# Full-height contraction in the attention context product, with the spare row of the value and key tiles zeroed at start-up

A Trainium2 kernel in raw Bass, reviewed for correctness before it was run.

## The reference

~~~python
import numpy as np
import jax
import jax.numpy as jnp
def _softmax(x, axis=-1):
    return jax.nn.softmax(x, axis=axis)
def _gelu(x):
    return jax.nn.gelu(x, approximate=True)
def _silu(x):
    return jax.nn.silu(x)
def _sigmoid(x):
    return jax.nn.sigmoid(x)
def _layernorm(x, axis=-1, eps=1e-05):
    m = jnp.mean(x, axis=axis, keepdims=True)
    v = jnp.var(x, axis=axis, keepdims=True)
    return (x - m) / jnp.sqrt(v + eps)
def _scatter_add(tgt, idx, src, axis=0):
    return tgt.at[idx].add(src)
def _segment_sum(src, seg, n):
    return jax.ops.segment_sum(src, seg, n)
kernel_name = 'mk_audio_tower_d1_tok_audfeat512_r4_466a31'
def setup_inputs(seed: int=0):
    np.random.seed(seed)
    _w = jnp.asarray
    def _rec_inputs():
        import jax
        import jax.numpy as jnp
        _rk = jax.random.key(seed)
        x = -0.000392918 + 0.999932 * jax.random.normal(jax.random.fold_in(_rk, 1), (8, 750, 128), jnp.float32)
        return x
    x = _rec_inputs()
    def _L0_tok_setup():
        import jax, jax.numpy as jnp
        import numpy as np
        B, T, C, H = (16, 512, 128, 512)
        FACTOR = 2
        def _warp(X, new_lens, new_T):
            cs = jnp.cumsum(new_lens, axis=1)
            grid = jnp.arange(new_T, dtype=X.dtype)
            P = jnp.maximum(cs[:, :, None] - grid[None, None, :], 0.0)
            Pm1 = jnp.pad(P, ((0, 0), (1, 0), (0, 0)))[:, :-1, :]
            shiftc = lambda A: jnp.pad(A, ((0, 0), (0, 0), (0, 1)))[:, :, 1:]
            Wt = -Pm1 + shiftc(Pm1) + P - shiftc(P)
            interp_weights = jnp.swapaxes(Wt, 1, 2)
            Xnew = interp_weights @ X
            return (Xnew, interp_weights)
        key = jax.random.key(seed)
        ks = jax.random.split(key, 7)
        w = lambda k, shape, fan_in: jax.random.normal(k, shape, jnp.float32) / np.sqrt(fan_in)
        return {'features': jax.random.normal(ks[0], (B, T, C), jnp.float32), 'W1': w(ks[1], (C, H), C), 'b1': jnp.zeros((H,), jnp.float32), 'W2': w(ks[2], (H, H), H), 'b2': jnp.zeros((H,), jnp.float32), 'W3': w(ks[3], (H, 1), H), 'b3': jnp.zeros((1,), jnp.float32)}
    _L0_tok_all = _L0_tok_setup()
    _L0_tok_in = {k: v for k, v in _L0_tok_all.items() if k in ('W1', 'b1', 'W2', 'b2', 'W3', 'b3')}
    del _L0_tok_all
    def _L0_attn_setup():
        import jax, jax.numpy as jnp
        import numpy as np
        DIM = 128
        H = 8
        C = 64
        HID = H * C
        NMEM = H
        def _rmsnorm_seq(x, w):
            n = jnp.sqrt(jnp.sum(x * x, axis=2, keepdims=True))
            return x / jnp.maximum(n, 1e-12) * w * jnp.asarray(DIM ** 0.5, x.dtype)
        key = jax.random.key(seed)
        ks = jax.random.split(key, 7)
        b, n = (4, 1024)
        x = jax.random.normal(ks[0], (b, n, DIM), dtype=jnp.float32)
        norm_w = jnp.ones((1, 1, DIM), dtype=jnp.float32)
        w_qkv = jax.random.normal(ks[1], (DIM, 3 * HID), dtype=jnp.float32) / np.sqrt(DIM)
        mem_kv = jax.random.normal(ks[2], (2, H, C, NMEM), dtype=jnp.float32)
        w_out = jax.random.normal(ks[3], (HID, DIM), dtype=jnp.float32) / np.sqrt(HID)
        b_out = jax.random.normal(ks[4], (DIM,), dtype=jnp.float32) * 0.01
        out_norm_w = jnp.ones((1, 1, DIM), dtype=jnp.float32)
        return {'x': x, 'norm_w': norm_w, 'w_qkv': w_qkv, 'mem_kv': mem_kv, 'w_out': w_out, 'b_out': b_out, 'out_norm_w': out_norm_w}
    _L0_attn_all = _L0_attn_setup()
    _L0_attn_in = {k: v for k, v in _L0_attn_all.items() if k in ('norm_w', 'w_qkv', 'mem_kv', 'w_out', 'b_out', 'out_norm_w')}
    del _L0_attn_all
    def _L0_ffn_setup():
        import jax, jax.numpy as jnp
        import numpy as np
        CAPACITY_FACTOR = 1.2
        key = jax.random.key(seed)
        k1, k2, k3 = jax.random.split(key, 3)
        B, S, D, E = (8, 1024, 128, 16)
        x = jax.random.normal(k1, (B, S, D), dtype=jnp.float32)
        switch_w = jax.random.normal(k2, (E, D), dtype=jnp.float32) * 0.02
        switch_b = jnp.zeros((E,), dtype=jnp.float32)
        expert_w = jax.random.normal(k3, (E, D, D), dtype=jnp.float32) * 0.02
        expert_b = jnp.zeros((E, D), dtype=jnp.float32)
        return {'x': x, 'switch_w': switch_w, 'switch_b': switch_b, 'expert_w': expert_w, 'expert_b': expert_b}
    _L0_ffn_all = _L0_ffn_setup()
    _L0_ffn_in = {k: v for k, v in _L0_ffn_all.items() if k in ('switch_w', 'switch_b', 'expert_w', 'expert_b')}
    del _L0_ffn_all
    return {'x': x, 'L0_tok_W1': _L0_tok_in['W1'], 'L0_tok_b1': _L0_tok_in['b1'], 'L0_tok_W2': _L0_tok_in['W2'], 'L0_tok_b2': _L0_tok_in['b2'], 'L0_tok_W3': _L0_tok_in['W3'], 'L0_tok_b3': _L0_tok_in['b3'], 'L0_attn_norm_w': _L0_attn_in['norm_w'], 'L0_attn_w_qkv': _L0_attn_in['w_qkv'], 'L0_attn_mem_kv': _L0_attn_in['mem_kv'], 'L0_attn_w_out': _L0_attn_in['w_out'], 'L0_attn_b_out': _L0_attn_in['b_out'], 'L0_attn_out_norm_w': _L0_attn_in['out_norm_w'], 'L0_ffn_switch_w': _L0_ffn_in['switch_w'], 'L0_ffn_switch_b': _L0_ffn_in['switch_b'], 'L0_ffn_expert_w': _L0_ffn_in['expert_w'], 'L0_ffn_expert_b': _L0_ffn_in['expert_b']}
def reference(x, L0_tok_W1, L0_tok_b1, L0_tok_W2, L0_tok_b2, L0_tok_W3, L0_tok_b3, L0_attn_norm_w, L0_attn_w_qkv, L0_attn_mem_kv, L0_attn_w_out, L0_attn_b_out, L0_attn_out_norm_w, L0_ffn_switch_w, L0_ffn_switch_b, L0_ffn_expert_w, L0_ffn_expert_b):
    import jax
    import jax.numpy as jnp
    def _L0_tok_ref(features, W1, b1, W2, b2, W3, b3):
        import jax, jax.numpy as jnp
        import numpy as np
        B, T, C, H = (16, 512, 128, 512)
        FACTOR = 2
        def _warp(X, new_lens, new_T):
            cs = jnp.cumsum(new_lens, axis=1)
            grid = jnp.arange(new_T, dtype=X.dtype)
            P = jnp.maximum(cs[:, :, None] - grid[None, None, :], 0.0)
            Pm1 = jnp.pad(P, ((0, 0), (1, 0), (0, 0)))[:, :-1, :]
            shiftc = lambda A: jnp.pad(A, ((0, 0), (0, 0), (0, 1)))[:, :, 1:]
            Wt = -Pm1 + shiftc(Pm1) + P - shiftc(P)
            interp_weights = jnp.swapaxes(Wt, 1, 2)
            Xnew = interp_weights @ X
            return (Xnew, interp_weights)
        Bq, Tq, Cq = features.shape
        h = jax.nn.gelu(features @ W1 + b1, approximate=False)
        h = jax.nn.gelu(h @ W2 + b2, approximate=False)
        new_lens = jax.nn.sigmoid((h @ W3 + b3)[..., 0])
        new_lens = new_lens / jnp.sum(new_lens, axis=1, keepdims=True) * (Tq / FACTOR)
        new_T = Tq // FACTOR
        Xnew, _ = _warp(features, new_lens, new_T)
        return Xnew
    def _L0_attn_ref(x, norm_w, w_qkv, mem_kv, w_out, b_out, out_norm_w):
        import jax, jax.numpy as jnp
        import numpy as np
        DIM = 128
        H = 8
        C = 64
        HID = H * C
        NMEM = H
        def _rmsnorm_seq(x, w):
            n = jnp.sqrt(jnp.sum(x * x, axis=2, keepdims=True))
            return x / jnp.maximum(n, 1e-12) * w * jnp.asarray(DIM ** 0.5, x.dtype)
        b, n, _ = x.shape
        scale = jnp.asarray(C ** (-0.5), x.dtype)
        xn = _rmsnorm_seq(x, norm_w)
        qkv = xn @ w_qkv
        q, k, v = jnp.split(qkv, 3, axis=2)
        def to_heads(t):
            return t.reshape(b, n, H, C).transpose(0, 2, 3, 1)
        q, k, v = map(to_heads, (q, k, v))
        mk = jnp.broadcast_to(mem_kv[0], (b, H, C, NMEM))
        mv = jnp.broadcast_to(mem_kv[1], (b, H, C, NMEM))
        k = jnp.concatenate([mk, k], axis=-1)
        v = jnp.concatenate([mv, v], axis=-1)
        q = jax.nn.softmax(q, axis=-2) * scale
        k = jax.nn.softmax(k, axis=-1)
        context = jnp.einsum('bhdn,bhen->bhde', k, v)
        out = jnp.einsum('bhde,bhdn->bhen', context, q)
        out = out.transpose(0, 3, 1, 2).reshape(b, n, HID)
        out = out @ w_out + b_out
        return _rmsnorm_seq(out, out_norm_w)
    def _L0_ffn_ref(x, switch_w, switch_b, expert_w, expert_b):
        import jax, jax.numpy as jnp
        import numpy as np
        CAPACITY_FACTOR = 1.2
        B, S, D = x.shape
        E = switch_w.shape[0]
        N = B * S
        xf = x.reshape(N, D)
        logits = xf @ switch_w.T + switch_b
        probs = jax.nn.softmax(logits, axis=-1)
        route_probs = jnp.max(probs, axis=-1)
        routes = jnp.argmax(probs, axis=-1)
        oh = jax.nn.one_hot(routes, E, dtype=jnp.int32)
        pos = jnp.take_along_axis(jnp.cumsum(oh, axis=0), routes[:, None], axis=1)[:, 0] - 1
        capacity = int(CAPACITY_FACTOR * N / E)
        keep = pos < capacity
        buf = jnp.zeros((E, capacity, D), dtype=xf.dtype).at[routes, pos].set(xf)
        y = jnp.einsum('ecd,efd->ecf', buf, expert_w) + expert_b[:, None, :]
        gathered = y[routes, jnp.minimum(pos, capacity - 1)]
        out = jnp.where(keep[:, None], gathered, xf) * route_probs[:, None]
        return out.reshape(B, S, D)
    h = _L0_tok_ref(x, L0_tok_W1, L0_tok_b1, L0_tok_W2, L0_tok_b2, L0_tok_W3, L0_tok_b3)
    h = h + _L0_attn_ref(_layernorm(h, axis=-1), L0_attn_norm_w, L0_attn_w_qkv, L0_attn_mem_kv, L0_attn_w_out, L0_attn_b_out, L0_attn_out_norm_w)
    h = h + _L0_ffn_ref(_layernorm(h, axis=-1), L0_ffn_switch_w, L0_ffn_switch_b, L0_ffn_expert_w, L0_ffn_expert_b)
    return h
_drawn_inputs = setup_inputs
def setup_inputs(seed=0):
    import zlib
    import numpy as np
    out = dict(_drawn_inputs(seed))
    spreads = {'L0_tok_b1': (0.0, 0.1),
     'L0_tok_b2': (0.0, 0.1),
     'L0_attn_norm_w': (1.0, 0.2),
     'L0_attn_out_norm_w': (1.0, 0.2),
     'L0_ffn_switch_b': (0.0, 0.1),
     'L0_ffn_expert_b': (0.0, 0.8)}
    factors = {'L0_ffn_expert_w': 4.549}
    for name, (base, spread) in spreads.items():
        noise = np.random.default_rng([zlib.crc32(name.encode()), seed]).standard_normal(out[name].shape)
        drawn = base * np.exp(spread * noise) if base else spread * noise
        out[name] = jnp.asarray(drawn.astype(out[name].dtype))
    for name, factor in factors.items():
        out[name] = (out[name] * factor).astype(out[name].dtype)
    return out
~~~

## The kernel before

This version passed the check below.

Parts that the change does not touch are left out, as marked.

~~~python
from contextlib import ExitStack
import numpy as np
import concourse.bass as bass
from concourse import mybir
F32 = mybir.dt.float32
F32R = mybir.dt.float32r
BF16 = mybir.dt.bfloat16
U32 = mybir.dt.uint32
I32 = mybir.dt.int32
ALU = mybir.AluOpType
ACT = mybir.ActivationFunctionType
AX = mybir.AxisListType
class Counted:
    def __init__(self, sem, per):
        self.sem, self.per = sem, per
    def count(self, b, k):
        return b * self.per + k
def after(eng, counted, b, k):
    eng.wait_ge(counted.sem, counted.count(b, k))
def audio_tower(nc, x, W1, b1, W2, b2, W3, b3, norm_w, w_qkv, mem_kv, w_out, b_out, out_norm_w,
                switch_w, switch_b, expert_w, expert_b, out):
    B, T, C = x.shape
    H = W1.shape[1]
    G = T // 2
    TP = 125
    TJ, GJ = T // TP, G // TP
    HK = H // 128
    HALF = T // 2
    HP = HALF + 1
    HEADS, D = mem_kv.shape[1], mem_kv.shape[2]
    NM = mem_kv.shape[3]
    HID = HEADS * D
    PAIRS = HID // 128
    NK = G + NM
    KEYS = [slice(a, min(a + 128, NK)) for a in range(0, NK, 128)]
    TOKS = [slice(a, min(a + 128, G)) for a in range(0, G, 128)]
    KJ = len(KEYS)
    MEM = G - TOKS[-1].start
    E = switch_w.shape[0]
    CAP = int(1.2 * B * G / E)
    SLOT_ROWS = B - 2
    N = SLOT_ROWS * G
    TS = 120
    ROOM = 2 * TS
    SLOTS = E * ROOM
    EPS = 1e-5
    ROOT_C = float(C) ** 0.5
    LAST = B - 1
    PRIOR = B - 2
    RING = 6
    with ExitStack() as ctx:
        def sb(name, shape, dt=F32):
            return ctx.enter_context(nc.sbuf_tensor(name, shape, dt))
        def counted(name, per):
            return Counted(ctx.enter_context(nc.semaphore(name)), per)
        def sem(name):
            return ctx.enter_context(nc.semaphore(name))
        slot_x = nc.dram_tensor("slot_x", [SLOTS + N, C], F32, kind="Internal").ap()
        slot_y = nc.dram_tensor("slot_y", [SLOTS, C], F32, kind="Internal").ap()
        psA = [ctx.enter_context(nc.psum_tensor(f"psA{i}", [128, 512], F32)) for i in range(2)]
        psB = [ctx.enter_context(nc.psum_tensor(f"psB{i}", [128, 512], F32)) for i in range(2)]
        psC = [ctx.enter_context(nc.psum_tensor(f"psC{i}", [128, 512], F32)) for i in range(4)]
# ... lines 63 to 110 left out
        A = sb("A", [TP, TJ, G])
# ... lines 112 to 117 left out
        xh = sb("xh", [C, G + 1], F32R); xl = sb("xl", [C, G + 1], F32R)
        v = sb("v", [128, KJ, HID])
        qm = sb("qm", [TP, GJ, HEADS])
        qa = sb("qa", [128, GJ, HID])
# ... lines 122 to 128 left out
        rk = sb("rk", [128, PAIRS])
        kT = sb("kT", [128, KJ, HID])
        qT = sb("qT", [128, GJ, PAIRS, TP])
        cbd = sb("cbd", [128, PAIRS, 128])
# ... lines 133 to 168 left out
        GR = GJ * C
# ... lines 170 to 180 left out
        rmw = osq
        ohT = {PRIOR: neg_g[0:E, :], LAST: kT[0:E, 0, 0:G]}
        s_w1 = sem("s_w1"); s_b1 = sem("s_b1"); s_w2 = sem("s_w2"); s_w3 = sem("s_w3")
        s_wr = sem("s_wr")
        s_ident = sem("s_ident")
        s_const = sem("s_const")
        s_csel = sem("s_csel")
        s_prep = sem("s_prep")
# ... lines 189 to 226 left out
        ROW_ORDER = [0, PRIOR, 1, 2, 3, LAST, 4, 5]
# ... lines 228 to 277 left out
        def _(sp):
            WIDE = TP // 16 * 16
# ... lines 280 to 304 left out
                             (onr[:], out_norm_w.rearrange("a b c -> (a b c)").partition_broadcast(TP)),
                             (ebs[:], expert_b), (swf[:], switch_w), (swbr[:], switch_b.partition_broadcast(TP)),
                             (ewf[:], expert_w.rearrange("e f d -> f e d"))):
                sp.dma_start(dst, src, allow_slow_non_contiguous=True).then_inc(s_wr, 16)
            sp.wait_ge(s_zero, 2)
            for i in range(2):
                rows = SLOTS // 2
                sp.dma_start(slot_x[i * rows:(i + 1) * rows].rearrange("(p r) c -> p r c", p=TS), zero).then_inc(s_zfill, 16)
            sp.wait_ge(s_zfill, 32)
            sp.dma_start(ebr[:].rearrange("p e c -> p (e c)"),
                         expert_b.rearrange("e c -> (e c)").partition_broadcast(128)).then_inc(s_eb, 16)
            for b in range(2, B):
                load_tokens(b, b - 1)
                load_next_tokens(b, b - 1)
            after(sp, c_sct, SLOT_ROWS - 1, 48)
            after(sp, c_z, LAST, TJ)
            for i in range(2):
                part = slot_x[i * 8 * ROOM:(i + 1) * 8 * ROOM].rearrange("(e s) c -> s e c", s=ROOM)
                sp.dma_start(sx_a[:, 8 * i:8 * i + 8, :], part[0:TS]).then_inc(s_sx[i], 16)
                sp.dma_start(sx_b[:, 8 * i:8 * i + 8, :], part[TS:ROOM]).then_inc(s_sx[i], 16)
            for i in range(4):
                part = slot_y[i * 4 * ROOM:(i + 1) * 4 * ROOM].rearrange("(e s) c -> s e c", s=ROOM)
                sp.wait_ge(s_ya, 2 * (i + 1))
                sp.dma_start(part[0:TS], ya[:, 4 * i:4 * i + 4, :]).then_inc(s_yst, 16)
                sp.wait_ge(s_yb, 2 * (i + 1))
                sp.dma_start(part[TS:ROOM], yb[:, 4 * i:4 * i + 4, :]).then_inc(s_yst, 16)
            for n, b in enumerate(ROW_ORDER):
                sp.wait_ge(s_res, n + 1)
                sp.dma_start(out[b].rearrange("(j p) c -> p j c", p=TP), yg[b]).then_inc(s_out, 16)
            sp.wait_ge(s_out, 16 * B)
        @block.gpsimd
        def _(pool):
            pool.memset(ident[:], 0.0).then_inc(s_csel, 1)
            pool.wait_ge(s_csel, 1)
            pool.affine_select(out=ident[:], in_=ident[:], compare_op=ALU.not_equal, fill=1.0, base=0,
                               pattern=[[-1, 128]], channel_multiplier=1).then_inc(s_ident, 1)
            pool.memset(xTh[:, :, HALF:HP].bitcast(F32), 0.0).then_inc(s_const, 1)
            pool.memset(xTl[:, :, HALF:HP].bitcast(F32), 0.0).then_inc(s_const, 1)
            pool.memset(xs[:, 0, :], 0.0).then_inc(s_zero, 1)
            pool.memset(ebr[:], 0.0).then_inc(s_zero, 1)
            pool.memset(ones[:], 1.0).then_inc(s_csel, 1)
            pool.memset(ones_b[:], 1.0).then_inc(s_csel, 1)
            pool.wait_ge(s_csel, 3)
            pool.affine_select(out=tri[:], in_=ones[0:TP, 0:TP], compare_op=ALU.is_ge, fill=0.0, base=-1,
                               pattern=[[1, TP]], channel_multiplier=-1).then_inc(s_const, 1)
            pool.affine_select(out=tri_b[:], in_=ones_b[:], compare_op=ALU.is_ge, fill=0.0, base=0,
                               pattern=[[1, TP]], channel_multiplier=-1).then_inc(s_const, 1)
            pool.iota(neg_g[:], pattern=[[-1, G]], base=0, channel_multiplier=0,
                      allow_small_or_imprecise_dtypes=True).then_inc(s_const, 1)
            pool.iota(rank[:], pattern=[[-1, E]], base=E, channel_multiplier=0,
                      allow_small_or_imprecise_dtypes=True).then_inc(s_const, 1)
            pool.iota(tok[:], pattern=[[TP, GJ]], base=SLOTS, channel_multiplier=1,
                      allow_small_or_imprecise_dtypes=True).then_inc(s_const, 1)
            pool.iota(rank_e[:], pattern=[[0, 1]], base=E, channel_multiplier=-1,
                      allow_small_or_imprecise_dtypes=True).then_inc(s_const, 1)
            pool.memset(p_half, 0.5).then_inc(s_const, 1)
            pool.memset(m_half, -0.5).then_inc(s_const, 1)
            pool.memset(euler[:], float(np.e)).then_inc(s_const, 1)
            pool.memset(sx[:], 0.0).then_inc(s_const, 1)
            pool.memset(parts[:], 1.0 / G).then_inc(s_const, 1)
            pool.memset(cbd[:], 0.0).then_inc(s_const, 1)
            pool.memset(cnt[:], 0.0).then_inc(s_const, 1)
            pool.memset(xh[:, G:G + 1].bitcast(F32), 0.0).then_inc(s_const, 1)
            pool.memset(xl[:, G:G + 1].bitcast(F32), 0.0).then_inc(s_const, 1)
            pool.wait_ge(s_const, N_CONST)
            def differences(b, prev):
                after(pool, c_x, b, 32)
                after(pool, c_xs, b, 16)
                if prev is not None:
                    after(pool, c_warp, prev, 1)
                pool.tensor_tensor(dx[:, 0:TJ - 1, :], xt[:, 0:TJ - 1, :], xt[:, 1:TJ, :], ALU.subtract)
                pool.tensor_tensor(dx[:, TJ - 1, :], xt[:, TJ - 1, :], xs[:, 0, :], ALU.subtract).then_inc(c_dx.sem, 1)
            def sigmoid_pow(b, prev):
                after(pool, c_nz, b, 1)
                if prev is not None:
                    after(pool, c_s, prev, 1)
                pool.tensor_tensor(sg[:, 1], euler[:], sg[:, 0], ALU.pow).then_inc(c_sig.sem, 1)
            def norm1(b, prev):
                after(pool, c_var, b, 2)
                if prev is not None:
                    after(pool, c_sc, prev, 4)
                pool.tensor_tensor(rs1[:, 2:4], rs1[:, 0:2], half[:], ALU.pow).then_inc(c_rs1.sem, 1)
            def norm2(b, prev):
                after(pool, c_ss, b, 3)
                if prev is not None:
                    after(pool, c_ro, prev, 1)
                pool.tensor_tensor(rs2[:, 0], ss[:], p_half, ALU.pow).then_inc(c_rs2.sem, 1)
            def norm3(b, prev):
                after(pool, c_var2, b, 1)
                if prev is not None:
                    after(pool, c_xf, prev, 1)
                pool.tensor_tensor(rs3[:, 1], rs3[:, 0], m_half, ALU.pow).then_inc(c_rs3.sem, 1)
            def counts(b, prev):
                if prev is not None:
                    after(pool, c_cnt, prev, 4)
                    after(pool, c_pos, prev, 1)
                pool.tensor_copy(cnt[:, 0, :], cnt[:, GJ, :]).then_inc(c_cnt.sem, 1)
                after(pool, c_oh, b, 1)
                for j in range(GJ):
                    after(pool, c_cnt, b, j + 1)
                    pool.tensor_tensor(cnt[:, j + 1, :], cnt[:, j, :], oh[:, j, :], ALU.add).then_inc(c_cnt.sem, 1)
            def scatter(b, prev):
                pool.wait_ge(s_zfill, 32)
                after(pool, c_pp, b, 2)
                after(pool, c_rm, b, 1)
                if prev is not None:
                    after(pool, c_sct, prev, 48)
                    after(pool, c_idx, prev, 9)
                after(pool, c_keep, b, 1)
                pool.tensor_scalar(place[:, 0], rm[:], -float(ROOM), float(SLOTS - 1), ALU.mult, ALU.add).then_inc(c_idx.sem, 1)
                after(pool, c_idx, b, 1)
                pool.tensor_tensor(place[:, 1], place[:, 0], pos[:], ALU.add).then_inc(c_idx.sem, 1)
                after(pool, c_idx, b, 2)
                pool.tensor_tensor(place[:, 2], place[:, 1], tok[:], ALU.subtract).then_inc(c_idx.sem, 1)
                after(pool, c_idx, b, 3)
                pool.tensor_tensor(place[:, 3], place[:, 2], keep[:], ALU.mult).then_inc(c_idx.sem, 1)
                after(pool, c_idx, b, 4)
                pool.tensor_tensor(place[:, 4], place[:, 3], tok[:], ALU.add).then_inc(c_idx.sem, 1)
                after(pool, c_idx, b, 5)
                pool.tensor_copy(idx_s[:], place[:, 4]).then_inc(c_idx.sem, 1)
                pool.tensor_scalar(place[:, 2], place[:, 4], float(SLOTS - 1), None, ALU.min).then_inc(c_idx.sem, 1)
                pool.tensor_scalar(tok[:], tok[:], float(G), None, ALU.add).then_inc(c_idx.sem, 1)
                after(pool, c_idx, b, 8)
# ... lines 428 to 451 left out
            def ending():
# ... lines 453 to 464 left out
                for b in range(1, SLOT_ROWS):
                    fetch(b)
            pipeline(pool, step, ending, lambda: pool.wait_ge(s_const, N_CONST))
        @block.scalar
        def _(act):
# ... lines 470 to 488 left out
                if prev is not None:
                    after(act, c_xn, prev, 1)
                    after(act, c_hres, prev, 1)
                copy(h[:].rearrange("p j c -> p (j c)"), bank_warp(b)[0:TP, 0:GJ * C]).then_inc(c_h.sem, 1)
            def xn_hi(b, prev):
                after(act, c_xnt, b, 1)
                if prev is not None:
                    after(act, c_k, prev, 4)
                copy(xh[:, 0:G], bank_xn(b)[:, 0:G]).then_inc(c_xh.sem, 1)
            def take_v(b, prev, j):
                after(act, c_v, b, j + 1)
                if prev is not None:
                    after(act, c_ctx, prev, 1)
                n = TOKS[j].stop - TOKS[j].start
                copy(v[0:n, j, :], bank_vq(b, j)[0:n, :]).then_inc(c_vc.sem, 1)
            def query_exp(b, j):
                after(act, c_qs, b, j + 1)
                nc.scalar.activation(q[:, j, :], q[:, j, :], ACT.Exp).then_inc(c_qe.sem, 1)
            def key_exp(b, prev, p):
                after(act, c_km, b, p + 1)
                if prev is not None and p == 0:
                    after(act, c_kt, prev, KJ)
                    after(act, c_rk, prev, 1)
                nc.scalar.activation(ek[:, p, :], bank_k(b, p)[:, 0:NK], ACT.Exp, bias=nkm[:, p:p + 1],
                                     accum_out=ksum[:, p:p + 1]).then_inc(c_ke.sem, 1)
            def route_exp(b, prev):
                after(act, c_ls, b, 1)
                nc.scalar.activation(le[:].rearrange("p j e -> p (j e)"), le[:].rearrange("p j e -> p (j e)"),
                                     ACT.Exp).then_inc(c_le.sem, 1)
            def take_kt(b, prev, j):
                after(act, c_kt, b, j + 1)
                if prev is not None:
                    after(act, c_ctx, prev, 1)
                n = KEYS[j].stop - KEYS[j].start
                copy(kT[0:n, j, :], psC[j][0:n, :]).then_inc(c_kta.sem, 1)
            def take_qt(b, prev, j):
                after(act, c_qt, b, j + 1)
                if prev is not None:
                    after(act, c_fin, prev, 1)
                copy(qT[:, j, :, :].rearrange("p a t -> p (a t)"), psC[j][:, 0:PAIRS * TP]).then_inc(c_qtc.sem, 1)
            def take_ctx(b, prev):
                after(act, c_ctx, b, 1)
                if prev is not None:
                    after(act, c_m, prev, 1)
                copy(cbd[D:128, :, D:128], psC[0][D:128, :].rearrange("p (a d) -> p a d", a=PAIRS)[:, :, D:128]).then_inc(c_cba.sem, 1)
                if ends(b):
                    copy(cbd[0:D, :, 0:D], psC[0][0:D, :].rearrange("p (a d) -> p a d", a=PAIRS)[:, :, 0:D]).then_inc(c_cbd.sem, 1)
            def take_xft(b, prev):
                after(act, c_xft, b, 1)
                if prev is not None:
                    after(act, c_lg, prev, 1)
                copy(xf_turned(b), bank_xf(b)[:, 0:G]).then_inc(c_xfc.sem, 1)
            def setup():
                act.wait_ge(s_prept, 1)
                copy(mvT[:], psC[0][0:NM, 0:HID]).then_inc(s_prepc, 1)
                act.wait_ge(s_prept, 2)
                copy(swT[:], psC[1][:, 0:E]).then_inc(s_prepc, 1)
                for i in range(4):
                    act.wait_ge(s_prept, 3 + i)
                    copy(ewT[:, 4 * i:4 * i + 4, :], psC[2 + i % 2][:].rearrange("p (e f) -> p e f", e=4)).then_inc(s_prepc, 1)
                act.wait_ge(s_prepc, 1)
                act.dma_start(v[MEM:MEM + NM, KJ - 1, :], mvT[:]).then_inc(s_mem, 16)
            def x_hi_next(m):
                if has_next(m):
                    for i in range(2):
                        x_hi(m + 1, m, i)
            def take_tokens(p):
                act.wait_ge(s_ext, p + 1)
                if p == 0:
                    after(act, c_h1l, LAST, 2)
                if p >= 2:
                    act.wait_ge(s_ey, p - 1)
                copy(sxT[:, p % 2, :], psA[0][:, 0:2 * ROOM]).then_inc(s_exc, 1)
            def take_outputs(p):
                if p == 0:
                    after(act, c_h1l, LAST, 2)
                    after(act, c_warp, LAST, 1)
                act.wait_ge(s_ey, p + 1)
                pair = slice(2 * p, 2 * p + 2)
                ps = psB[p % 2][0:TS, :].rearrange("p (e c) -> p e c", c=C)
                copy(ya[:, pair, :], ps[:, 0:2, :]).then_inc(s_ya, 1)
                copy(yb[:, pair, :], ps[:, 2:4, :]).then_inc(s_yb, 1)
            def step(m, f, k, r):
                if m is not None:
                    gelu1(m, before(m), 0, 0)
                    gelu1(m, before(m), 0, 1)
                if f is not None:
                    gelu2(f, 5)
                if k is not None:
                    take_kt(k, before(k), 0)
                if m is not None:
                    gelu1(m, before(m), 0, 2)
                if k is not None:
                    take_kt(k, before(k), 1)
                if m is not None:
                    gelu1(m, before(m), 0, 3)
                if k is not None:
                    take_kt(k, before(k), 2)
                if m is not None:
                    gelu1(m, before(m), 1, 0)
                if m is not None:
                    gelu1(m, before(m), 1, 1)
                if k is not None:
                    for j in range(GJ):
                        take_qt(k, before(k), j)
                    take_ctx(k, before(k))
                if m is not None:
                    gelu1(m, before(m), 1, 2)
                    gelu1(m, before(m), 1, 3)
                    gelu2(m, 0)
                if f is not None:
                    take_h(f, before(f))
                if m is not None:
                    gelu2(m, 1)
                    gelu2(m, 2)
                if f is not None:
                    xn_hi(f, before(f))
                    for j in range(GJ):
                        take_v(f, before(f), j)
                if m is not None:
                    gelu2(m, 3)
                if f is not None:
                    query_exp(f, 0)
# ... lines 612 to 626 left out
            def ending():
                f, k = LAST, PRIOR
                gelu2(f, 5)
                for j in range(KJ):
                    take_kt(k, before(k), j)
                take_ctx(k, before(k))
# ... lines 633 to 651 left out
                take_tokens(3)
                for j in range(KJ):
                    take_kt(f, k, j)
                take_outputs(3)
# ... lines 656 to 677 left out
        def _(pe):
            mm = nc.tensor.matmul
            def split(ps, wh, wl, mh, ml):
                mm(ps, wh, ml, start=True, stop=False)
                mm(ps, wl, mh, start=False, stop=False)
                return mm(ps, wh, mh, start=False, stop=True)
            def x_transposed(b, prev, i, k):
                after(pe, c_x, b, 32)
# ... lines 686 to 701 left out
            def layer2(b, prev, j):
# ... lines 703 to 711 left out
                for k in range(HK):
                    hi, lo = h1h[:, k, i, cols], h1l[:, k, i, cols]
                    mm(ps, lo, W2h[:, k, :], start=k == 0, stop=False)
                    mm(ps, hi, W2l[:, k, :], start=False, stop=False)
                    last = mm(ps, hi, W2h[:, k, :], start=False, stop=k == HK - 1)
                last.then_inc(c_l2.sem, 1)
            def sums(b, prev):
# ... lines 719 to 722 left out
                if prev is not None:
                    after(pe, c_ke, prev, PAIRS)
                mm(psC[3][0:TP, 0:1], tri[:], pre[:, TJ - 1:TJ], start=True, stop=True)
                mm(psC[3][0:TP, 1:2], parts[:], pre[:, TJ - 1:TJ], start=True, stop=True).then_inc(c_cs.sem, 1)
            def warp(b, prev):
                after(pe, c_clip, b, 1)
# ... lines 729 to 734 left out
                for g in range(GJ):
                    for j in range(TJ):
                        last = mm(bank_warp(b)[0:TP, g * C:(g + 1) * C], A[:, j, g * TP:(g + 1) * TP], dx[:, j, :],
                                  start=j == 0, stop=j == TJ - 1)
                last.then_inc(c_warp.sem, 1)
# ... lines 740 to 749 left out
            def values(b, prev, j):
                after(pe, c_xl, b, 1)
                if prev is None:
                    pe.wait_ge(s_prep, N_PREP)
                if j == 0 and row_is(b, LAST):
                    after(pe, c_qtc, prev, 3)
                elif j == 0:
                    after(pe, c_h, b, 1)
                elif j == 1:
                    after(pe, c_csn, b, 1)
                elif row_is(b, LAST):
                    after(pe, c_ms, prev, 1)
                elif prev is not None:
                    after(pe, c_o, prev, 1)
                cols, w = TOKS[j], slice(2 * HID, 3 * HID)
                ps = bank_vq(b, j)[0:cols.stop - cols.start, :]
                split(ps, xh[:, cols], xl[:, cols], Wqh[:, w], Wql[:, w]).then_inc(c_v.sem, 1)
            def queries(b, prev, j):
                after(pe, c_vc, b, j + 1)
                ps = bank_vq(b, j)[0:TP, :]
                cols, w = slice(j * TP, (j + 1) * TP), slice(0, HID)
                split(ps, xh[:, cols], xl[:, cols], Wqh[:, w], Wql[:, w]).then_inc(c_q.sem, 1)
            def keys(b, prev, p):
                if p >= 1:
                    after(pe, c_qs, b, p)
                else:
                    after(pe, c_xl, b, 1)
                if row_is(b, LAST) and p == 0:
                    after(pe, c_o, b - 1, 1)
                bank = bank_k(b, p)
                w = slice(HID + p * 128, HID + (p + 1) * 128)
                split(bank[:, 0:G + 1], Wqh[:, w], Wql[:, w], xh[:], xl[:])
                mm(bank[:, G:NK], ident[:], mkv[:, 0, p, :], start=True, stop=True).then_inc(c_k.sem, 1)
            def k_transposed(b, prev, j):
                after(pe, c_ke, b, 4)
                if j == 1 and prev is not None and not row_is(b, LAST):
                    after(pe, c_pp, prev, 1)
                n = KEYS[j].stop - KEYS[j].start
                for p in range(PAIRS):
                    last = nc.tensor.transpose(psC[j][0:n, p * 128:(p + 1) * 128], ek[:, p, KEYS[j]], ident[:])
                last.then_inc(c_kt.sem, 1)
            def q_transposed(b, prev, j):
                after(pe, c_qn, b, 1)
                after(pe, c_kta, b, j + 1)
                if ends(b) and j == 0:
                    after(pe, c_cba, b, 1)
                    after(pe, c_cbd, b, 1)
                for p in range(PAIRS):
                    last = nc.tensor.transpose(psC[j][:, p * TP:(p + 1) * TP], q[:, j, p * 128:(p + 1) * 128],
                                               ident[0:TP, 0:TP])
                last.then_inc(c_qt.sem, 1)
            def context(b, prev):
                after(pe, c_vc, b, KJ)
                after(pe, c_kta, b, KJ)
                if prev is None:
                    pe.wait_ge(s_mem, 16)
                if not ends(b):
                    after(pe, c_qtc, b, 1)
                for p in range(PAIRS):
                    d = slice(p * 128, (p + 1) * 128)
                    for j in range(KJ):
                        n = KEYS[j].stop - KEYS[j].start
                        last = mm(psC[0][:, d], v[0:n, j, d], kT[0:n, j, d], start=j == 0, stop=j == KJ - 1)
                last.then_inc(c_ctx.sem, 1)
            def fold(b, prev):
                after(pe, c_cba, b, 1)
                after(pe, c_cbd, b, 1)
                after(pe, c_qtc, b, 2)
                for p in range(PAIRS):
                    last = mm(psC[1][:, p * C:(p + 1) * C], cbd[:, p, :], wo[:, p, :], start=True, stop=True)
                last.then_inc(c_m.sem, 1)
            def attend(b, prev):
                after(pe, c_ms, b, 1)
                after(pe, c_qtc, b, 3)
                for j in range(GJ):
                    for p in range(PAIRS):
                        last = mm(psC[0][0:TP, j * C:(j + 1) * C], qT[:, j, p, :], m[:, p, :], start=p == 0, stop=p == PAIRS - 1)
                last.then_inc(c_fin.sem, 1)
            def xf_transposed(b, m):
                after(pe, c_xf, b, 1)
                if m is not None:
                    after(pe, c_g1, m, 8)
                if row_is(b, LAST):
                    after(pe, c_qtc, b, 3)
                if row_is(b, PRIOR):
                    after(pe, c_xl, LAST, 1)
                for j in range(GJ):
                    last = nc.tensor.transpose(bank_xf(b)[:, j * TP:(j + 1) * TP], xf[:, j, :], ident[0:TP, 0:TP])
                last.then_inc(c_xft.sem, 1)
            def logits(b, m):
                after(pe, c_xfc, b, 1)
                if m is not None:
                    after(pe, c_g1, m, 7)
                if row_is(b, LAST):
                    after(pe, c_ke, b, PAIRS)
                for j in range(GJ):
                    last = mm(bank_lg(b)[0:TP, j * E:(j + 1) * E], xf_turned(b)[:, j * TP:(j + 1) * TP], swT[:], start=True, stop=True)
                last.then_inc(c_lg.sem, 1)
            def positions(b, f):
                after(pe, c_oh, b, 1)
                after(pe, c_cnt, b, 4)
                if f is not None:
                    after(pe, c_ke, f, 1)
                ps = bank_pos(b)[0:TP, 0:GJ * E]
                mm(ps, tri_b[:], oh[:].rearrange("p j e -> p (j e)"), start=True, stop=False)
                mm(ps, ones_b[:], cnt[:, 0:GJ, :].rearrange("p j e -> p (j e)"), start=False, stop=True).then_inc(c_pos.sem, 1)
            def setup():
                pe.wait_ge(s_wr, 16 * N_WR)
                for p in range(PAIRS):
                    last = nc.tensor.transpose(psC[0][0:NM, p * 128:(p + 1) * 128], mkv[:, 1, p, :], ident[:])
                last.then_inc(s_prept, 1)
                nc.tensor.transpose(psC[1][:, 0:E], swf[:], ident[0:E, 0:E]).then_inc(s_prept, 1)
                for i in range(4):
                    if i >= 2:
                        pe.wait_ge(s_prepc, 1 + i)
                    for k in range(4):
                        last = nc.tensor.transpose(psC[2 + i % 2][:, k * 128:(k + 1) * 128], ewf[:, 4 * i + k, :], ident[:])
                    last.then_inc(s_prept, 1)
                pe.wait_ge(s_const, N_CONST)
            def x_next(m, k):
                if has_next(m):
                    for i in range(2):
                        x_transposed(m + 1, m, i, k)
            def expert_tokens(p):
# ... lines 874 to 883 left out
            def expert_products(p):
# ... lines 885 to 893 left out
                bias = ebr[0:1, 2 * p:2 * p + 2, :].rearrange("p e c -> p (e c)").unsqueeze(1).to_broadcast([1, 2, 2 * C])
                mm(ps[0:TS, :].rearrange("p (t n) -> p t n", t=2), ones[0:1, 0:TS], bias, start=True, stop=False)
                for i in range(2):
                    w = ewT[:, 2 * p + i, :]
                    mm(ps[0:TS, i * C:(i + 1) * C], xT[:, i * ROOM:i * ROOM + TS], w, start=False, stop=False)
                    last = mm(ps[0:TS, (2 + i) * C:(3 + i) * C], xT[:, i * ROOM + TS:(i + 1) * ROOM], w, start=False, stop=i == 1)
                last.then_inc(s_ey, 1)
            def chosen_on_rows(b):
# ... lines 902 to 909 left out
            def dense_bias(b):
# ... lines 911 to 919 left out
                for j in range(GJ):
                    mm(banks_dense(b)[j][0:TP, 0:C], ohT[b][:, j * TP:(j + 1) * TP], ebs[:], start=True, stop=False)
            def dense(b, e):
                pe.wait_ge(s_only[b], e + 2)
                for j in range(GJ):
                    last = mm(banks_dense(b)[j][0:TP, 0:C], only[b][e][:, j * TP:(j + 1) * TP], ewT[:, e, :], start=False, stop=e == E - 1)
                last.then_inc(s_dense[b], 1)
            def step(m, f, k, r):
# ... lines 928 to 992 left out
            def ending():
                f, k = LAST, PRIOR
                for j in range(KJ):
                    k_transposed(k, before(k), j)
                sums(f, before(f))
# ... lines 998 to 1019 left out
                expert_tokens(3)
                for j in range(KJ):
                    k_transposed(f, k, j)
                expert_products(3)
# ... lines 1024 to 1053 left out
            for i in range(2):
                x_transposed(0, None, i, None)
            pe.wait_ge(s_const, 2)
            pe.wait_ge(s_prep, 2)
            pipeline(pe, step, ending, setup)
        @block.vector
        def _(dve):
            vec = nc.vector
            def setup():
# ... lines 1063 to 1068 left out
                vec.tensor_tensor(Wql[:], Wqf, Wqh[:], ALU.subtract).then_inc(s_prep, 1)
                dve.wait_ge(s_const, N_CONST)
                dve.wait_ge(s_prep, N_PREP)
            def x_lo(b, prev, i):
# ... lines 1073 to 1133 left out
            def moments1(b, prev):
# ... lines 1135 to 1137 left out
                after(dve, c_bn, b, 3)
                dve.wait_ge(s_const, N_CONST)
                for j in range(GJ):
                    last = vec.bn_aggr(mv1[:, j, :], st[:, j, :])
# ... lines 1142 to 1240 left out
            def moments2(b, prev):
# ... lines 1242 to 1244 left out
                after(dve, c_bn2, b, 3)
                dve.wait_ge(s_const, N_CONST)
                for j in range(GJ):
                    last = vec.bn_aggr(mv2[:, j, :], st2[:, j, :])
# ... lines 1249 to 1453 left out
                    query_max(f, k, j)
                for p in range(PAIRS):
                    key_max(f, k, p)
                normal2(k, r)
                keep_h(f, k)
                key_sum(f, k)
                query_sum(f, k)
                query_norm(f, k)
                take_logits(k, r)
                route(k, r)
                spread_choice(k)
                probability(k, r)
                place_in_expert(k, r)
                keep_base(k, r)
                take_m(f, k)
                own_experts(k)
                for e in range(4):
                    own_tokens(k, e)
                out_norm(f, k)
                own_tokens(k, 4)
                own_tokens(k, 5)
                residual(f, k)
                moments2(f, k)
                own_tokens(k, 6)
                own_tokens(k, 7)
                normal2(f, k)
                for e in range(8, 13):
                    own_tokens(k, e)
                take_logits(f, k)
                route(f, k)
                spread_choice(f)
                probability(f, k)
                for e in range(13, E):
                    own_tokens(k, e)
                place_in_expert(f, k)
                keep_base(f, k)
                own_experts(f)
                for e in range(8):
                    own_tokens(f, e)
                finish_row(0)
                for e in range(8, E):
                    own_tokens(f, e)
                finish_row(PRIOR)
                finish_row(1)
                finish_row(2)
                finish_row(3)
                finish_row(LAST)
                for b in range(4, SLOT_ROWS):
                    finish_row(b)
            dve.wait_ge(s_w1, 16)
            vec.tensor_copy(W1h[:], W1f[:]).then_inc(s_prep, 1)
            dve.wait_ge(s_prep, 1)
            vec.tensor_tensor(W1l[:], W1f[:], W1h[:], ALU.subtract).then_inc(s_prep, 1)
            for i in range(2):
                x_lo(0, None, i)
            dve.wait_ge(s_w2, 16)
            vec.tensor_copy(W2h[:], W2f).then_inc(s_prep, 1)
            dve.wait_ge(s_prep, 3)
            vec.tensor_tensor(W2l[:], W2f, W2h[:], ALU.subtract).then_inc(s_prep, 1)
            dve.wait_ge(s_w3, 32)
            pipeline(dve, step, ending, setup)
N_CONST = 17
N_WR = 12
N_PREP = 8
_INS = ['x', 'L0_tok_W1', 'L0_tok_b1', 'L0_tok_W2', 'L0_tok_b2', 'L0_tok_W3', 'L0_tok_b3', 'L0_attn_norm_w',
        'L0_attn_w_qkv', 'L0_attn_mem_kv', 'L0_attn_w_out', 'L0_attn_b_out', 'L0_attn_out_norm_w',
        'L0_ffn_switch_w', 'L0_ffn_switch_b', 'L0_ffn_expert_w', 'L0_ffn_expert_b']
def kernel(**inputs):
    import concourse.bacc as _bacc
    from concourse.bass_utils import run_bass_kernel_spmd as _run
    nc = _bacc.Bacc("TRN2", target_bir_lowering=False, num_devices=1)
    arrays, args = {}, []
    for name in _INS:
        a = np.ascontiguousarray(inputs[name])
        arrays[f"in_{name}"] = a
        args.append(nc.dram_tensor(f"in_{name}", a.shape, mybir.dt.from_np(a.dtype), kind="ExternalInput").ap())
    rows, tokens, channels = inputs["x"].shape
    args.append(nc.dram_tensor("out_0", (rows, tokens // 2, channels), F32, kind="ExternalOutput").ap())
    audio_tower(nc, *args)
    r = _run(nc, [arrays], core_ids=[0])
    return r.results[0]["out_0"]
~~~

## The change

The context product used to contract the third key block over 127 partitions, because 375 tokens plus 8 memory slots make 383 keys. The change clears the last block of `v` and `kT` once at start-up, so the spare row holds zero and every matmul in `context` can use all 128 partitions with one operand shape. The two new memsets are counted in `s_const`. The DMA that places the memory values in `v` waits for all constants, so that clearing cannot overwrite them.

~~~diff
--- before.py
+++ after.py
@@ -362,8 +362,10 @@
             pool.memset(euler[:], float(np.e)).then_inc(s_const, 1)
             pool.memset(sx[:], 0.0).then_inc(s_const, 1)
             pool.memset(parts[:], 1.0 / G).then_inc(s_const, 1)
             pool.memset(cbd[:], 0.0).then_inc(s_const, 1)
+            pool.memset(v[:, KJ - 1, :], 0.0).then_inc(s_const, 1)
+            pool.memset(kT[:, KJ - 1, :], 0.0).then_inc(s_const, 1)
             pool.memset(cnt[:], 0.0).then_inc(s_const, 1)
             pool.memset(xh[:, G:G + 1].bitcast(F32), 0.0).then_inc(s_const, 1)
             pool.memset(xl[:, G:G + 1].bitcast(F32), 0.0).then_inc(s_const, 1)
             pool.wait_ge(s_const, N_CONST)
@@ -546,8 +548,9 @@
                 for i in range(4):
                     act.wait_ge(s_prept, 3 + i)
                     copy(ewT[:, 4 * i:4 * i + 4, :], psC[2 + i % 2][:].rearrange("p (e f) -> p e f", e=4)).then_inc(s_prepc, 1)
                 act.wait_ge(s_prepc, 1)
+                act.wait_ge(s_const, N_CONST)
                 act.dma_start(v[MEM:MEM + NM, KJ - 1, :], mvT[:]).then_inc(s_mem, 16)
             def x_hi_next(m):
                 if has_next(m):
                     for i in range(2):
@@ -807,10 +810,9 @@
                     after(pe, c_qtc, b, 1)
                 for p in range(PAIRS):
                     d = slice(p * 128, (p + 1) * 128)
                     for j in range(KJ):
-                        n = KEYS[j].stop - KEYS[j].start
-                        last = mm(psC[0][:, d], v[0:n, j, d], kT[0:n, j, d], start=j == 0, stop=j == KJ - 1)
+                        last = mm(psC[0][:, d], v[:, j, d], kT[:, j, d], start=j == 0, stop=j == KJ - 1)
                 last.then_inc(c_ctx.sem, 1)
             def fold(b, prev):
                 after(pe, c_cba, b, 1)
                 after(pe, c_cbd, b, 1)
@@ -1511,9 +1513,9 @@
             dve.wait_ge(s_prep, 3)
             vec.tensor_tensor(W2l[:], W2f, W2h[:], ALU.subtract).then_inc(s_prep, 1)
             dve.wait_ge(s_w3, 32)
             pipeline(dve, step, ending, setup)
-N_CONST = 17
+N_CONST = 19
 N_WR = 12
 N_PREP = 8
 _INS = ['x', 'L0_tok_W1', 'L0_tok_b1', 'L0_tok_W2', 'L0_tok_b2', 'L0_tok_W3', 'L0_tok_b3', 'L0_attn_norm_w',
         'L0_attn_w_qkv', 'L0_attn_mem_kv', 'L0_attn_w_out', 'L0_attn_b_out', 'L0_attn_out_norm_w',
~~~

## The check

The check is the build for the chip, then a run in the instruction-level simulator with its race detector on. The run must end, and the outputs must be finite and agree with the reference within bounds. The ways it can end:

A. it passes
B. a data race: two accesses to the same memory (SBUF, PSUM or DRAM) that nothing orders, a PSUM bank conflict among them
C. a semaphore race: a wait that different increments can meet, or an increment or clear that is not ordered with a wait and can change what the wait sees
D. deadlock or hang: instructions wait on each other for ever, whether the build finds the cycle, the simulator stops, or the run times out
E. NaN or inf turns up in an output or on the way
F. wrong values: finite, but they differ from the reference by more than the check allows
G. a read of memory that was never written or still holds another tile's data, or an access out of bounds
H. the build refuses the kernel: no space, an operand or instruction that the hardware rules do not allow, or a check of the builder such as low-precision accumulation
I. the chip stops the program with an error

## The review, before the run

**Shapes.** G = 375, NM = 8 and NK = 383, so `KEYS` is 0:128, 128:256, 256:383 and KJ = 3. `TOKS` ends at 375, so MEM = 119. Blocks 0 and 1 already used 128 rows, and only block 2 changes, from 127 rows to 128.

**Row 127 of block 2.** In `v`, `take_v` writes rows 0:119 and the memory DMA writes 119:127. In `kT`, `take_kt` writes rows 0:127. Nothing shown writes row 127 of either tile after the memsets, so it stays 0 for all eight rows of the batch. The extra term is 0 × 0, added in fp32. Both factors are cleared, so the simulator's NaN fill of unwritten memory cannot reach `psC[0]`. Clearing only one of them would have left row 127 of the other unwritten.

**Count of `s_const`.**
- Before the change: xTh, xTl, tri, tri_b, neg_g, rank, tok, rank_e, p_half, m_half, euler, sx, parts, cbd, cnt, xh, xl make 17.
- With `v` and `kT` the total is 19, which matches `N_CONST = 19`.
- The only literal wait shown is `pe.wait_ge(s_const, 2)`, and the first two increments are still xTh and xTl.
- Every increment comes from the Pool queue, so no other engine can meet a wait early.

**Memset of `v` against the memory DMA.** Both write `v[119:127, 2, :]`. The added `act.wait_ge(s_const, N_CONST)` stands on the issuing engine directly before `act.dma_start(v[MEM:MEM + NM, KJ - 1, :], mvT[:])`. Without it the DMA would wait only for `s_prepc`, which does not order it after Pool. It is the right wait in the right place.

**Memsets against the ACT copies.** `take_v` needs `c_v` and `take_kt` needs `c_kt`. PE raises both after its `setup`, which ends in `pe.wait_ge(s_const, N_CONST)`. ACT's own setup now waits too.

**Memsets against the PE reads.** `context` runs after the same PE wait. On the first row it also waits for `s_mem` at 16, which now implies all constants. Later rows keep `c_vc` and `c_kta` at KJ. Reuse is still guarded by `c_ctx` of the previous row in `take_v` and `take_kt`, and those waits cover the wider read.

**Deadlock.** The Pool constants wait only for `s_csel`, which Pool itself raises. Nothing before the last constant depends on ACT, PE, DVE or a DMA, so the new ACT wait always ends.

**Aliases, the place of least trust.** The memsets run at the very start, so a weight staged in `v` or `kT` would be destroyed or raced.
- `W2f` and `Wqf` are views whose definitions are left out.
- `W2f` needs 4 × 512 = 2048 floats per partition, and `v` and `kT` have 1536 each.
- `Wqf` needs 1536, which would fit. If it lay in `v`, the old memory DMA would already have written over bytes that DVE reads for `Wql`, with no `s_prep` wait shown on ACT. The earlier version passed the race detector.
- `qa` is allocated with 128 partitions and the same 1536 floats, although queries need only 125 rows. That makes it the natural home for `Wqf`.
- The one visible alias, `ohT[LAST] = kT[0:E, 0, 0:G]`, lies in block 0 and the memset touches block 2. Block 0 is also rewritten for each row of the batch.

**Hardware rules.** GpSimd writes SBUF only, starting at partition 0. The matmul operands are [128, 128] fp32 from SBUF. The output stays 128 columns of one bank, with `start` and `stop` unchanged. The earlier version already issued this shape for blocks 0 and 1.

**Numerics.** The result is unchanged, since the added product is exactly zero.

Chances: A 93%, B 3%, C 0.5%, D 0.5%, E 1%, F 1%, G 0.5%, H 0.4%, I 0.1%.

Forecast: A

## The result

The version passed the check. It also gave the right result on a Trainium2 chip.

## An earlier try

An earlier version of this change failed with a data race:

~~~text
RaceCondition: Serialization hazard (Pool instruction with Q7 core 6 writing SBUF partitions 96-111 then Pool instruction with Q7 core 0 writing SBUF partitions 96-111): the earlier instruction is Pool instruction #25 and engine Pool is only synchronized with Pool instructions through #13 when the current instruction issues; two Q7 cores both reading, or both writing, the same 16 SBUF partitions at the same time can corrupt data and hang the Pool engine (seen on trn2 hardware). Make the Pool engine wait for the earlier instruction's completion before it issues the current one.
Earlier instruction:
I-182 :  PL Memset out=[dt.float32@cbd_set:[[512, 128], [1, 512]]] mode=Const constant=0  update:S[s_const]++1
Current instruction:
I-183 :  PL Memset out=[dt.float32@v_set+148480:[[1536, 32], [1, 512]]] mode=Const constant=0  update:S[s_const]++1
~~~

From that version to this one:

~~~diff
--- before.py
+++ after.py
@@ -357,20 +357,20 @@
                       allow_small_or_imprecise_dtypes=True).then_inc(s_const, 1)
             pool.iota(rank_e[:], pattern=[[0, 1]], base=E, channel_multiplier=-1,
                       allow_small_or_imprecise_dtypes=True).then_inc(s_const, 1)
             pool.memset(p_half, 0.5).then_inc(s_const, 1)
             pool.memset(m_half, -0.5).then_inc(s_const, 1)
             pool.memset(euler[:], float(np.e)).then_inc(s_const, 1)
             pool.memset(sx[:], 0.0).then_inc(s_const, 1)
             pool.memset(parts[:], 1.0 / G).then_inc(s_const, 1)
             pool.memset(cbd[:], 0.0).then_inc(s_const, 1)
-            pool.memset(v[96:128, KJ - 1, :], 0.0).then_inc(s_const, 1)
-            pool.memset(kT[96:128, KJ - 1, :], 0.0).then_inc(s_const, 1)
+            pool.memset(v[:, KJ - 1, :], 0.0).then_inc(s_const, 1)
+            pool.memset(kT[:, KJ - 1, :], 0.0).then_inc(s_const, 1)
             pool.memset(cnt[:], 0.0).then_inc(s_const, 1)
             pool.memset(xh[:, G:G + 1].bitcast(F32), 0.0).then_inc(s_const, 1)
             pool.memset(xl[:, G:G + 1].bitcast(F32), 0.0).then_inc(s_const, 1)
             pool.wait_ge(s_const, N_CONST)
             def differences(b, prev):
                 after(pool, c_x, b, 32)
                 after(pool, c_xs, b, 16)
                 if prev is not None:
                     after(pool, c_warp, prev, 1)
@@ -543,18 +543,19 @@
             def setup():
                 act.wait_ge(s_prept, 1)
                 copy(mvT[:], psC[0][0:NM, 0:HID]).then_inc(s_prepc, 1)
                 act.wait_ge(s_prept, 2)
                 copy(swT[:], psC[1][:, 0:E]).then_inc(s_prepc, 1)
                 for i in range(4):
                     act.wait_ge(s_prept, 3 + i)
                     copy(ewT[:, 4 * i:4 * i + 4, :], psC[2 + i % 2][:].rearrange("p (e f) -> p e f", e=4)).then_inc(s_prepc, 1)
                 act.wait_ge(s_prepc, 1)
+                act.wait_ge(s_const, N_CONST)
                 act.dma_start(v[MEM:MEM + NM, KJ - 1, :], mvT[:]).then_inc(s_mem, 16)
             def x_hi_next(m):
                 if has_next(m):
                     for i in range(2):
                         x_hi(m + 1, m, i)
             def take_tokens(p):
                 act.wait_ge(s_ext, p + 1)
                 if p == 0:
                     after(act, c_h1l, LAST, 2)
~~~

## Which parts matter

Each of these was run through the same check:

- the change without its part at lines 366 to 366 (from `pool.memset(cnt[:], 0.0).then_inc(s_const, 1)`) of the kernel before: deadlocked ("DeadlockException: Deadlock detected! / simulate(): machine quiescent with 5 timeline(s) still parked — deadlock: /   core 0 I-1557: parked on SemWait { wait: SyncWait { sync_type: semaphore, id: 115, ant_name: Some("c_x"), wait_mode: sem_ge_imm, wait_value: Some(64), wait_reg: None }, receive_overhead_ns: 12 }")
- the change without its part at lines 550 to 550 (from `act.dma_start(v[MEM:MEM + NM, KJ - 1, :], mvT[:]).then_inc(s_mem, 16)`) of the kernel before: passed the check
- the change without its part at lines 811 to 812 (from `n = KEYS[j].stop - KEYS[j].start`) of the kernel before: passed the check

## Why

**Pool against Pool: the place that an earlier try decides.** Consecutive Pool instructions are not a barrier between the eight Q7 cores, as the Trainium skill's "GPSIMD Engine Reference" states. The earlier try cleared only `v[96:128, KJ - 1, :]` and `kT[96:128, KJ - 1, :]`. Its message names `cbd_set` over 128 partitions, with core 6 on partitions 96-111, then `v_set+148480` over 32 partitions, with core 0 on the same 96-111.

The offset fits: 96 × 1536 + 2 × 512 = 148480, so the write starts at partition 96, block 2. By that message a Pool instruction starting at partition 96 gives those partitions to core 0. Nothing on Pool waits between the two memsets.

In the passing version `pool.memset(v[:, KJ - 1, :], 0.0)` and its `kT` twin start at partition 0 and cover 128, like `cbd`. Each core then meets only its own partitions, and one core's writes need no wait against another's.

The version without the added ACT wait differs from the earlier try, as printed, only in these partition ranges, and it passed. The range alone therefore cleared this failure.

**The spare row.** G = 375 and NM = 8 give 383 keys, so block 2 has 127 rows. The shown writers of block 2 cover `v` rows 0:119 and 119:127 and `kT` rows 0:127. Row 127 keeps the memset's zero in both, so `mm(psC[0][:, d], v[:, j, d], kT[:, j, d], ...)` adds 0 × 0. Clearing one tile only would leave row 127 of the other unwritten (not run). The version that kept the 127-row contraction also passed, so the memsets do no harm by themselves.

**The count.** Pool raises `s_const` 17 times before the change and 19 after it, and `N_CONST` is 19. The version without the two memsets kept 19 and deadlocked. In Pool's stream the remaining 17 increments come first, then `pool.wait_ge(s_const, N_CONST)`. No later instruction and no other engine shown raises `s_const`, so Pool waits for increments that do not exist. `differences` and all later Pool work stand behind that wait.

The message prints one parked timeline of five, a wait on `c_x` for 64. How that wait hangs on Pool runs through lines that are left out. Because the count failed first, this run does not show what an uncleared row 127 does.

**Memset of `v` against the memory DMA.** Both write rows 119:127 of block 2. In the final version `act.wait_ge(s_const, N_CONST)` stands directly before the DMA on the engine that issues it, and a DMA so issued cannot start before the clear ends. The version without this line also passed the race detector. The check therefore did not need it. A second path of order may run through the left-out `pipeline` and step code, but the evidence does not settle which.

**Reuse over rows.** `take_v` and `take_kt` wait for `c_ctx` of the previous row, and `context` waits for `c_vc` and `c_kta` at KJ. Row 127 is never rewritten by any shown line, so the taller read adds no new conflict.

## On a chip

The final version also gave the right result on a Trainium2 chip, but the page does not say how many runs that was. The version without the ACT wait is shown only in the simulator, so whether the chip keeps the clear of `v` ahead of the memory DMA without that line is not run. This rests on the results and the code shown.

## The review in hindsight

The forecast was right. The steps that decided it hold up: 19 increments against `N_CONST = 19`, the zero of row 127 in both tiles, and the unchanged reuse waits. The run without the memsets confirms that the count matters.

There are two real flaws. The review never treated Pool against Pool as a race. It noted "GpSimd writes SBUF only, starting at partition 0" under hardware rules, as a matter of legality. That same start partition is part of the range change that cleared the earlier try's failure. The new memsets follow `pool.memset(cbd[:], 0.0)` with no wait between them, so the assignment of Q7 cores to partitions deserved a line in the list of risks.

The second flaw is "Without it the DMA would wait only for `s_prepc`, which does not order it after Pool." The version without the added wait passed the race detector. The review took the wait in front of the DMA as the whole chain and did not follow `s_prepc` back through `s_prept` and PE to whatever precedes PE's `setup`. Part of that chain is left out above, so the safe statement was that the wait is sufficient, not that it is necessary.

## What to carry to other kernels

When a Pool instruction is added or its partition range changed, compare its start partition and extent with those of the Pool instructions before it that no wait has covered. A range starting at partition 96 put core 0 on partitions that core 6 might still be writing, while a full 128-partition range kept each core on its own. When a wait's target is a hand-kept constant such as `N_CONST`, recount the increments, because 17 against 19 deadlocked here. Call a wait necessary only after following every other path to the same order.
